# A change to a kernel

A Trainium2 kernel in raw Bass. Each change is traced through the code before it is run; then its result is given, and at the end why.

## The inputs

From the reference program:

~~~python
kernel_name = 'mk_audio_tower_d1_tok_audfeat1024_r4_fa134e'
~~~

The reference program's inputs, by name, type and shape:

~~~text
x: float32 [4, 512, 256]
L0_tok_general_token: float32 [1, 1, 256]
L0_tok_W_qkv: float32 [256, 768]
L0_tok_b_qkv: float32 [768]
L0_tok_W_proj: float32 [256, 256]
L0_tok_b_proj: float32 [256]
L0_tok_ln_g: float32 [256]
L0_tok_ln_b: float32 [256]
L0_attn_pos: float32 [511, 1, 256]
L0_attn_in_proj_weight: float32 [768, 256]
L0_attn_in_proj_bias: float32 [768]
L0_attn_pos_proj_weight: float32 [256, 256]
L0_attn_pos_proj_bias: float32 [256]
L0_attn_out_proj_weight: float32 [256, 256]
L0_attn_out_proj_bias: float32 [256]
L0_attn_r_w_bias: float32 [16, 16]
L0_attn_r_r_bias: float32 [16, 16]
L0_ffn_gate_w: float32 [32, 256]
L0_ffn_gate_bias: float32 [32]
L0_ffn_expert_gate: float32 [32, 128, 256]
L0_ffn_expert_up: float32 [32, 128, 256]
L0_ffn_expert_down: float32 [32, 256, 128]
L0_ffn_shared_gate: float32 [256, 256]
L0_ffn_shared_up: float32 [256, 256]
L0_ffn_shared_down: float32 [256, 256]
~~~

## The kernel

This version passes the check below. Parts that the changes do not touch are left out, as marked.

~~~python
from contextlib import ExitStack
import numpy as np
import concourse.bass as bass
from concourse import mybir
F32 = mybir.dt.float32
F32R = mybir.dt.float32r
ALU = mybir.AluOpType
ACT = mybir.ActivationFunctionType
AX_X = mybir.AxisListType.X
B, N, C, H = 4, 512, 256, 16
HD = C // H
L = N + 1
LP = 516
HALF = LP // 2
KC = C // 128
# ... lines 16 to 18 left out
CH = 103
QSIZE = [CH] * 4 + [LP - 4 * CH]
KSIZE = [CH] * 4 + [L - 4 * CH]
PAIRS = H // 2
# ... lines 23 to 29 left out
INNER = 128
UNITS = 4
# ... lines 32 to 36 left out
WU = 3 * KC * INNER
RING = 6
def f32(ap):
    return ap.bitcast(F32)
# ... lines 41 to 49 left out
def token_attention(nc, d, h0, early, early_loaded):
    with ExitStack() as ctx:
        def sb(name, shape, dt=F32):
            return ctx.enter_context(nc.sbuf_tensor("a_" + name, shape, dt))
        def sem(name):
            return ctx.enter_context(nc.semaphore("a_" + name))
        x = sb("x", [128, KC, B, LP])
        w_qk = early[:, 0:KC * 2 * PAIRS * 128].rearrange("p (k i n) -> p k i n", k=KC, i=2)
        w_v = sb("w_v", [128, KC, C])
        w_proj = sb("w_proj", [128, KC, C])
        cols = sb("cols", [128, 64])
        rows = sb("rows", [128, 2, C])
        ident = sb("ident", [128, 128])
        mean_all = sb("mean_all", [128, 128])
        B_QK, CB_QK, MASK, B_P, LN_G, LN_B, GT = 0, 16, 32, 34, 36, 38, 40
        whi = sb("whi", [128, KC, 2, PAIRS * 128], F32R)
        wlo = sb("wlo", [128, KC, 2, PAIRS * 128], F32R)
        vhi = sb("vhi", [128, KC, C], F32R)
# ... lines 68 to 81 left out
        ctok = sb("ctok", [CH, NCH, C])
        ctxt = sb("ctxt", [128, NCH, KC, CH])
        g = sb("g", [128, 32])
# ... lines 85 to 90 stand in the diff
        w_high = sem("w_high")
        w_low = sem("w_low")
        x_high = sem("x_high")
# ... lines 94 to 111 left out
        PRO = halves("P", 0, range(4)) + halves("M", 0, range(20)) + halves("N", 0, range(2))
# ... lines 113 to 143 left out
                pe.wait_ge(freed[u.slot], u.n)
        def span(half):
            return slice(half * HALF, half * HALF + HALF)
# ... lines 147 to 160 stand in the diff
                pool.wait_ge(k_zeroed, 1)
                nc.gpsimd.memset(f32(k_op[0:64, 1]), 0.0).then_inc(k_zeroed, 1)
                pool.wait_ge(k_zeroed, 2)
# ... lines 164 to 166 left out
            def _(pe):
                gp = ps_o[:, 0, :]
                pe.wait_ge(loaded, LOADED)
                for j in range(KC):
                    for k in range(KC):
                        m = nc.tensor.matmul(gp[:, j:j + 1], w_proj[:, k, 128 * j:128 * j + 128],
                                             cols[:, GT + k:GT + k + 1], start=k == 0, stop=k == KC - 1)
                m.then_inc(gt_pe, 1)
                pe.wait_ge(gt_dve, 1)
                for k in range(KC):
                    m = nc.tensor.matmul(gp[:, 2:3], mean_all[:], g[:, k:k + 1], start=k == 0, stop=k == KC - 1)
                m.then_inc(gt_pe, 1)
                pe.wait_ge(gt_dve, 3)
                for k in range(KC):
                    m = nc.tensor.matmul(gp[:, 3:4], mean_all[:], g[:, 4 + k:5 + k], start=k == 0, stop=k == KC - 1)
                m.then_inc(gt_pe, 1)
                def project(u, pair, qk, half):
                    fill_wait(pe, u)
                    c0 = pair * 128
                    split_matmul(nc, u.tile[:, 0:HALF],
                                 [(whi[:, k, qk, c0:c0 + 128], wlo[:, k, qk, c0:c0 + 128]) for k in range(KC)],
                                 [(xhi[:, k, span(half)], xlo[:, k, span(half)])
                                  for k in range(KC)]).then_inc(filled[u.slot], 1)
                def values(u, c):
                    fill_wait(pe, u)
                    ks = slice(c * CH, c * CH + KSIZE[c])
                    split_matmul(nc, u.tile[0:KSIZE[c], 0:C],
                                 [(xhi[:, k, ks], xlo[:, k, ks]) for k in range(KC)],
                                 [(vhi[:, k, :], vlo[:, k, :]) for k in range(KC)]).then_inc(filled[u.slot], 1)
# ... lines 196 to 203 left out
                def turn_max(u, pl, half):
                    fill_wait(pe, u)
                    for c in range(NCH):
                        lo, hi = c * CH, c * CH + QSIZE[c]
                        a, z = max(lo, half * HALF), min(hi, half * HALF + HALF)
                        if a < z:
                            m = nc.tensor.matmul(u.tile[:, a - half * HALF:z - half * HALF],
                                                 mcols[0:QSIZE[c], pl, c, :], ident[0:QSIZE[c], a - lo:z - lo],
# ... lines 212 to 219 left out
                def weigh_values(grp, c, piece, b, s, last):
                    half, quarter = piece // 2, piece % 2
                    a, z = quarter * (HALF // 2 + 1), HALF // 2 + 1 if quarter == 0 else HALF
                    for j in range(4):
                        consumed(pe, use("T", s, 4 * c + j, half, b, last))
                        m = nc.tensor.matmul(ps_o[32 * j:32 * j + 32, half, a:z],
                                             vaug[0:KSIZE[c], c, 4 * grp + j, :],
# ... lines 227 to 234 stand in the diff
                    for half in range(2):
                        project(pro("P", i, half), i // 2, i % 2, half)
                for i in range(4):
# ... lines 238 to 243 left out
                for i in range(2):
                    for half in range(2):
                        project(pro("N", i, half), 2, i, half)
                def batch(b, last):
                    for s in range(1, 5):
# ... lines 249 to 291 left out
                        for half, (c0, c1) in enumerate(((0, 4), (4, NCH))):
                            u = use("S", s, 0, half, b, last)
                            fill_wait(pe, u)
                            for c in range(c0, c1):
                                at = (c - c0) * 128
                                m = nc.tensor.transpose(u.tile[0:CH, at:at + 128], osb[:, c * CH:c * CH + CH], ident[:])
                            m.then_inc(filled[u.slot], 1)
                    pe.wait_ge(ctx_ready, b * 4 + 5)
                    for i, (c0, c1) in enumerate(TURNS):
                        u = use("C", 4, i, 0, b, last)
                        fill_wait(pe, u)
                        for c in range(c0, c1):
                            for k in range(KC):
                                at = ((c - c0) * KC + k) * 128
                                m = nc.tensor.transpose(u.tile[:, at:at + CH], ctok[:, c, k * 128:k * 128 + 128],
                                                        ident[0:CH, 0:CH])
                        m.then_inc(filled[u.slot], 1)
                    for i, (c0, c1) in enumerate(TURNS):
                        consumed(pe, use("C", 4, i, 0, b, last))
                        for c in range(c0, c1):
                            u = use("O", 4, c, 0, b, last)
                            fill_wait(pe, u)
                            for k in range(KC):
                                m = nc.tensor.matmul(u.tile[0:CH, 0:C], ctxt[:, c, k, :], w_proj[:, k, :],
                                                     start=k == 0, stop=k == KC - 1)
                            m.then_inc(filled[u.slot], 1)
                with pe.Fori(0, B - 1) as b:
                    batch(b, False)
                batch(B - 1, True)
# ... lines 321 to 331 stand in the diff
                def high_part(u, pair, qk):
                    act.wait_ge(filled[u.slot], u.n + 1)
                    cb = CB_QK + qk * PAIRS + pair
                    nc.scalar.activation(part[:, u.slot, :], u.tile[:, 0:HALF],
                                         ACT.Identity, bias=cols[:, cb:cb + 1],
                                         scale=cols[:, MASK + qk:MASK + qk + 1]).then_inc(part_ready, 1)
                act.wait_ge(gt_dve, 10)
# ... lines 339 to 342 left out
                for i in range(2):
                    for half in range(2):
                        high_part(pro("N", i, half), 2, i)
                def batch(b, last):
                    for s in range(1, 5):
# ... lines 348 to 362 left out
                        nc.scalar.activation(osb[:].rearrange("p (h n) -> p h n", h=2), ps_o[:, :, 0:HALF],
                                             ACT.Copy).then_inc(o_copied, 1)
# ... lines 365 to 368 left out
                    for i, (c0, c1) in enumerate(TURNS):
                        u = use("C", 4, i, 0, b, last)
                        act.wait_ge(filled[u.slot], u.n + 1)
# ... lines 372 to 377 stand in the diff
            @block.vector
            def _(dve):
                gp = ps_o[:, 0, :]
                def c_(i, n=1):
                    return cols[:, i:i + n]
                dve.sem_inc(ctx_ready, 1)
                dve.wait_ge(gt_pe, 1)
                nc.vector.tensor_tensor(g[:, 0:2], gp[:, 0:2], c_(B_P, 2), ALU.add).then_inc(gt_dve, 1)
                dve.wait_ge(gt_pe, 2)
                dve.wait_ge(gt_dve, 1)
                nc.vector.tensor_scalar(g[:, 2:4], g[:, 0:2], gp[:, 2:3], None, ALU.subtract).then_inc(gt_dve, 1)
                dve.wait_ge(gt_dve, 2)
                nc.vector.tensor_tensor(g[:, 4:6], g[:, 2:4], g[:, 2:4], ALU.mult).then_inc(gt_dve, 1)
                dve.wait_ge(gt_pe, 3)
                nc.vector.tensor_scalar(g[:, 7:8], gp[:, 3:4], EPS, None, ALU.add).then_inc(gt_dve, 1)
                dve.wait_ge(gt_act, 1)
                nc.vector.reciprocal(g[:, 9:10], g[:, 8:9]).then_inc(gt_dve, 1)
                dve.wait_ge(gt_dve, 5)
                nc.vector.scalar_tensor_tensor(g[:, 10:11], g[:, 9:10], g[:, 9:10], g[:, 7:8], ALU.mult,
                                               ALU.mult).then_inc(gt_dve, 1)
                dve.wait_ge(gt_dve, 6)
                nc.vector.tensor_scalar(g[:, 11:12], g[:, 10:11], -0.5, 1.5, ALU.mult, ALU.add).then_inc(gt_dve, 1)
                dve.wait_ge(gt_dve, 7)
                nc.vector.tensor_scalar(g[:, 12:14], g[:, 2:4], g[:, 9:10], g[:, 11:12], ALU.mult,
                                        ALU.mult).then_inc(gt_dve, 1)
                dve.wait_ge(gt_dve, 8)
                nc.vector.tensor_tensor(g[:, 14:16], g[:, 12:14], c_(LN_G, 2), ALU.mult).then_inc(gt_dve, 1)
# ... lines 405 to 417 stand in the diff
                                            f32(xhi[:]), ALU.subtract).then_inc(x_low, 1)
                def operand(u, pair, qk, half, n):
                    dve.wait_ge(part_ready, n + 1)
# ... lines 421 to 423 left out
                    for dst, lo, hi in parts:
                        m = nc.vector.scalar_tensor_tensor(dst, u.tile[lo:hi, 0:HALF], cols[lo:hi, cb:cb + 1],
                                                           f32(part[lo:hi, u.slot, :]), ALU.add, ALU.subtract)
# ... lines 427 to 434 left out
                def negate(n):
                    nc.vector.tensor_tensor(mx1[:], mx[:, :, :, 0], mx[:, :, :, 1], ALU.max).then_inc(max_done, 1)
                    dve.wait_ge(max_done, n + 1)
                    nc.vector.tensor_scalar(negm[:], mx1[:], -1.0, None, ALU.mult).then_inc(neg_done, 1)
# ... lines 439 to 443 left out
                    nc.vector.tensor_tensor(cols_of[:, :, :, :, 49], neg4, cols_of[:, :, :, :, 48],
                                            ALU.subtract).then_inc(mcols_ready, 1)
# ... lines 446 to 450 left out
                dve.wait_ge(zero_mx, 1)
                for i in range(20):
                    for half in range(2):
# ... lines 454 to 459 stand in the diff
                def batch(b, last):
                    for s in range(1, 5):
                        ahead = not (last and s == 4)
                        if s == 1:
                            for c in range(NCH):
                                u = use("V", s, c, 0, b, last)
                                dve.wait_ge(filled[u.slot], u.n + 1)
                                nc.vector.tensor_tensor(
                                    vaug[0:KSIZE[c], c, :, 0:HD],
                                    u.tile[0:KSIZE[c], 0:C].rearrange("p (h d) -> p h d", h=H),
                                    rows[0:KSIZE[c], 0, :].rearrange("p (h d) -> p h d", h=H),
                                    ALU.add).then_inc(freed[u.slot], 1)
                        for i in range(2):
                            for half in range(2):
# ... lines 474 to 476 left out
                                nc.vector.tensor_tensor(q, f32(q), u.tile[:, 0:HALF], ALU.add).then_inc(freed[u.slot], 1)
# ... lines 478 to 494 left out
                        for half, (c0, c1) in enumerate(((0, 4), (4, NCH))):
# ... lines 496 to 500 left out
                            nc.vector.tensor_tensor(
                                ctok[:, c0:c1, 64 * (s - 1):64 * s].rearrange("p c (j x) -> p c j x", j=4),
                                heads[:, :, :, 0:HD], rsum[:, c0:c1].unsqueeze(3).to_broadcast([CH, c1 - c0, 4, HD]),
                                ALU.mult).then_inc(freed[u.slot], 1)
                            consumed(dve, u)
                        dve.sem_inc(ctx_ready, 1)
                    for c in range(NCH):
                        u = use("O", 4, c, 0, b, last)
                        dve.wait_ge(filled[u.slot], u.n + 1)
                        nc.vector.tensor_tensor(h0[:, bass.ds(b * NCH + c, 1), :].rearrange("p t f -> p (t f)"),
                                                u.tile[0:CH, 0:C], rows[0:CH, 1, :],
                                                ALU.add).then_inc(freed[u.slot], 1)
# ... lines 513 to 515 left out
EARLY_PARTS = [("w_in", KC * QKVB), ("w_q", KC * C), ("w_pos", KC * C), ("w_out", KC * C), ("w_gate", KC * E),
               ("own", KC * REL * H), ("pos", KC * REL), ("small", 16), ("ident", 128)]
EARLY = sum(n for _, n in EARLY_PARTS)
def early_views(early):
    views, a = [], 0
    for name, n in EARLY_PARTS:
        v = early[:, a:a + n]
# ... lines 523 to 529 stand in the diff
        def sem(name):
            return ctx.enter_context(nc.semaphore("b_" + name))
        W2 = REL * H
        w_in, w_q, w_pos, w_out, w_gate, own, pos, small, ident = early_views(early)
# ... lines 534 to 571 left out
        rows_loaded = sem("rows_loaded")
# ... lines 573 to 577 left out
        bias_ready = sem("bias_ready")
# ... lines 579 to 626 left out
        def weighted_values(engine, p, t):
            return engine.tensor_tensor(
                prod[:, t, :, :].rearrange("p s (h e) -> p s h e", e=HD),
                sc[:, t, :].rearrange("p (s h) -> p s h", h=H).unsqueeze(3).to_broadcast([CH, B, H, HD]),
                tiles_of(p)[:, :, 2 * C:3 * C].rearrange("p s (h e) -> p s h e", e=HD), ALU.mult)
        def tiles_of(p):
            return buffer(p)[:, 0:B * QKVB].rearrange("p (t f) -> p t f", t=B)
        with nc.Block() as block:
            @block.sync
# ... lines 636 to 641 stand in the diff
                    for b in range(B):
                        m = nc.tensor.transpose(tb[:, k, b * CH:(b + 1) * CH], xn[:, b, 128 * k:128 * k + 128],
                                                ident[0:CH, 0:CH])
# ... lines 645 to 660 left out
                pe.wait_ge(early_loaded, 16)
# ... lines 662 to 671 left out
                for k in range(KC):
                    m = nc.tensor.matmul(xb[:, 1, W2 * 2:W2 * 3], qrr_all[:, k, :], pblk[:, k, :],
                                         start=k == 0, stop=k == KC - 1)
# ... lines 675 to 684 stand in the diff
                    def turn_output(b):
                        n = c * B + b
                        pe.wait_ge(ctx_ready, n + 1 + 1)
                        pe.wait_ge(c_copied, n - 1 + 2)
                        pe.wait_ge(lg_read, c + 1)
                        for k in range(KC):
                            m = nc.tensor.transpose(xb[:, b % 2, k * 128:k * 128 + CH],
                                                    ctx_t[:, b, 128 * k:128 * k + 128], ident[0:CH, 0:CH])
# ... lines 693 to 743 left out
            def _(pool):
                P = nc.gpsimd
                pool.wait_ge(rows_loaded, ROWS)
                pool.wait_ge(early_loaded, 16)
                P.tensor_scalar(ones2[:], ident[0:2, :], 0.0, 1.0, ALU.mult, ALU.add)
                P.tensor_tensor(in_rows[:, 0, 0:C], in_rows[:, 0, 0:C], in_rows[:, 1, 0:C], ALU.add).then_inc(bias_ready, 1)
                for i, (a, z) in enumerate(((0, 3 * C), (3 * C, QKVB))):
# ... lines 751 to 753 left out
                    else:
                        pool.wait_ge(bias_ready, 1)
                    P.tensor_copy(parts, row).then_inc(bias_ready, 1)
                    pool.wait_ge(bias_ready, 4 * i + 2)
                    P.tensor_tensor(row, row, f32(parts), ALU.subtract).then_inc(bias_ready, 1)
                    pool.wait_ge(bias_ready, 4 * i + 3)
                    P.tensor_scalar(row, row, pick[:, 1:2], None, ALU.mult)
                    P.tensor_scalar(parts, f32(parts), pick[:, 0:1], None, ALU.mult).then_inc(bias_ready, 1)
                    pool.wait_ge(bias_ready, 4 * i + 4)
                    P.tensor_tensor(parts, f32(parts), row, ALU.add).then_inc(bias_ready, 1)
                def chunk(c, p, ahead):
# ... lines 765 to 767 left out
                    for t in (1, 2, 3):
                        nc.gpsimd.tensor_tensor(prod[:, t, :, :], qk[:, t, 0:C].unsqueeze(1).to_broadcast([CH, B, C]),
                                                qk[:, :, C:2 * C], ALU.mult).then_inc(qk_done, 1)
                    hb = of_chunk(h0[:], c)
                    nc.gpsimd.tensor_tensor(hb, hb, out_row[0:CH, :].unsqueeze(1).to_broadcast([CH, B, C]),
                                            ALU.add).then_inc(h_bias, 1)
# ... lines 774 to 778 left out
            def _(act):
                act.wait_ge(early_loaded, 16)
# ... lines 781 to 785 left out
                nc.scalar.activation(ghi[:], w_gate, ACT.Copy).then_inc(setup_act, 1)
                def high(c):
                    for k in range(KC):
                        act.wait_ge(turned, c * KC + k + 1)
                        nc.scalar.activation(hT[:, k, :], tb[:, k, 0:BLKP], ACT.Copy).then_inc(hi_ready, 1)
# ... lines 791 to 798 left out
                def store_projection(k, p, b):
                    act.wait_ge(qkv_full, k * B + b + 1)
                    nc.scalar.activation(tiles_of(p)[:, b, :], pq[b % 2][0:CH].rearrange("p i n -> p (i n)")[:, 0:QKVB],
                                         ACT.Copy).then_inc(qkv_read, 1)
# ... lines 803 to 817 left out
                def chunk(c, p, ahead):
                    for b in range(B):
# ... lines 820 to 822 left out
                        nc.scalar.activation(cT[:, b % 2, :, :],
                                             xb[:, b % 2, 0:256].rearrange("p (k n) -> p k n", k=KC)[:, :, 0:CH],
                                             ACT.Copy).then_inc(c_copied, 1)
# ... lines 826 to 839 left out
                    for k in range(KC):
                        act.wait_ge(x2_turned, c * KC + k + 1)
                        nc.scalar.activation(xT[:, k, :], xb[:, k, 0:BLKP], ACT.Copy).then_inc(x2hi, 1)
# ... lines 843 to 864 left out
                    nc.scalar.activation(lgT[0:E, :], xb[0:E, 0, 0:BLKP], ACT.Copy).then_inc(lgT_read, 1)
# ... lines 866 to 868 left out
                    nc.scalar.activation(of_chunk(lg[:], c), xb[0:CH, 1, :].rearrange("p (b e) -> p b e", b=B)[:, :, 0:E],
                                         ACT.Copy).then_inc(lg_read, 1)
# ... lines 871 to 873 left out
            def _(dve):
# ... lines 875 to 902 left out
                dve.wait_ge(early_loaded, 16)
# ... lines 904 to 920 left out
                dve.wait_ge(rows_loaded, ROWS)
# ... lines 922 to 927 left out
                def low(c):
                    for k in range(KC):
                        dve.wait_ge(hi_ready, c * KC + k + 1)
                        V.tensor_tensor(hTl[:, k, :], tb[:, k, 0:BLKP], f32(hT[:, k, :]),
                                        ALU.subtract).then_inc(lo_ready, 1)
# ... lines 933 to 939 left out
                V.tensor_tensor(glo[:], w_gate, f32(ghi[:]), ALU.subtract).then_inc(rel_ready, 1)
# ... lines 941 to 946 left out
                def scores(c, p, do):
# ... lines 948 to 957 left out
                    V.tensor_tensor(by_head, by_head, over_s, ALU.subtract).then_inc(shifted, 1)
# ... lines 959 to 962 left out
                def chunk(c, p, ahead):
# ... lines 964 to 970 left out
                    step(V.tensor_tensor(m2[:], sc[:, :, 0:2 * H], sc[:, :, 2 * H:4 * H], ALU.add))
                    step(V.tensor_tensor(m1[:], m2[:, :, 0:H], m2[:, :, H:2 * H], ALU.add))
                    step(V.reciprocal(m1[:], m1[:]))
                    V.tensor_tensor(by_head, by_head, over_s, ALU.mult).then_inc(p_ready, 1)
                    dve.wait_ge(p_ready, c + 1)
                    for t in range(B):
# ... lines 977 to 980 left out
                        step(V.tensor_tensor(prod[:, t, 0:2, :], prod[:, t, 0:2, :], prod[:, t, 2:4, :], ALU.add))
                        V.tensor_tensor(ctx_t[:, t, :], prod[:, t, 0, :], prod[:, t, 1, :], ALU.add).then_inc(ctx_ready, 1)
# ... lines 983 to 985 left out
                    for b in range(B):
                        t = b * NCH + c
                        dve.wait_ge(out_full, c * B + b + 1 + 2)
                        V.tensor_tensor(hs[:, b, :], pq[b // 2][0:CH, b % 2, 0:C],
                                        h0[:, bass.ds(t, 1), :].rearrange("p t f -> p (t f)"), ALU.add).then_inc(h_done, 1)
# ... lines 991 to 1002 left out
                    for k in range(KC):
                        dve.wait_ge(x2hi, c * KC + k + 1)
                        V.tensor_tensor(xTl[:, k, :], xb[:, k, 0:BLKP], f32(xT[:, k, :]),
# ... lines 1006 to 1012 stand in the diff
        def sem(name):
            return ctx.enter_context(nc.semaphore("e_" + name))
        stage = sb("stage", [128, 2, UNITS * WU])
        wh = sb("wh", [128, 2, UNITS * WU], F32R)
        wl = sb("wl", [128, 2, UNITS * WU], F32R)
        sel_in = early[0:2 * E, :].rearrange("p (e n) -> p e n", e=E)
# ... lines 1019 to 1025 stand in the diff
            a = h0[:].rearrange("p t n -> p (t n)")[:, used[0]:used[0] + n]
            used[0] += n
            if len(shape) == 3:
                return a.rearrange("p (t g e) -> p t g e", t=shape[0], g=shape[1])
            return a.rearrange("p (t e) -> p t e", t=shape[0])
        choice, masked, left = (area(TILES, E) for _ in range(3))
        top = area(TILES, TOPK)
        big, small = (area(TILES * EGROUPS, GE // 2) for _ in range(2))
# ... lines 1034 to 1039 stand in the diff
        hv = sb("hv", [128, 2, BLKP])
        hh = sb("hh", [128, 2, BLKP], F32R)
        hl = sb("hl", [128, 2, BLKP], F32R)
        ps = [[ctx.enter_context(nc.psum_tensor(f"e_{n}{i}", [128, 512], F32)) for n in ("g", "u", "w")]
              for i in range(2)]
        ps_y = [ctx.enter_context(nc.psum_tensor(f"e_y{i}", [128, 512], F32)) for i in range(KC)]
        sel_loaded = sem("sel_loaded")
        sel_ready = sem("sel_ready")
        rows_loaded = sem("rows_loaded")
        scored = sem("scored")
# ... lines 1050 to 1053 left out
        w_loaded = [sem("w_loaded0"), sem("w_loaded1")]
        w_high = sem("w_high")
        w_low = sem("w_low")
# ... lines 1057 to 1068 left out
        with nc.Block() as block:
            def yv(nb):
                return y[:].rearrange("p k t n -> p k (t n)")[:, :, bass.ds(nb * BLKP, BLKP)]
# ... lines 1072 to 1082 stand in the diff
                with sp.Fori(0, NB) as nb:
                    sp.wait_ge(y_added, (G - 1) * NB + nb + 2)
                    sp.dma_start(out.rearrange("(k p) n -> p k n", k=KC)[:, :, bass.ds(nb * BLKP, BLKP)],
                                 yv(nb)).then_inc(stored, 16)
                sp.wait_ge(stored, NB * 16)
            def xv(x, k, nb):
                return x[:, k].rearrange("p t n -> p (t n)")[:, bass.ds(nb * BLKP, BLKP)]
            def weights(slot, u, kind, k):
                a = u * WU + kind * KC * INNER + k * INNER
                return wh[:, slot, a:a + INNER], wl[:, slot, a:a + INNER]
            @block.gpsimd
            def _(pool):
                def split_weights(i, a, z):
                    pool.wait_ge(w_high, i + 1)
                    s = i % 2
                    return nc.gpsimd.tensor_tensor(wl[:, s, a:z], stage[:, s, a:z], f32(wh[:, s, a:z]), ALU.subtract)
                PART = UNITS * WU // 8
                for n in range(NB * groups[0][0]):
                    if 1 <= n <= 8:
                        m = split_weights(1, (n - 1) * PART, n * PART)
                        if n == 8:
                            m.then_inc(w_low, 1)
                    pool.wait_ge(high_done, n + 1)
                    nc.gpsimd.tensor_tensor(hl[:, n % 2, :], hv[:, n % 2, :], f32(hh[:, n % 2, :]),
                                            ALU.subtract).then_inc(low_done, 1)
                for i in range(2, G):
                    split_weights(i, 0, UNITS * WU).then_inc(w_low, 1)
            @block.tensor
            def _(pe):
                def up(i, u, nb, n):
# ... lines 1113 to 1115 left out
                    xs = [(xv(xh, k, nb), xv(xl, k, nb)) for k in range(KC)]
# ... lines 1117 to 1133 left out
                def turn_route():
                    pe.wait_ge(sel_ready, 1)
                    pe.wait_ge(rows_loaded, 32)
                    pe.wait_ge(routed, 1)
                    for t in range(TILES):
# ... lines 1139 to 1145 stand in the diff
                pe.sem_inc(down_done, 2)
                pe.wait_ge(w_low, 1)
                for u in range(2):
                    up(0, u, 0, u)
                for i, (U, _) in enumerate(groups):
                    def block_of(nb, nxt):
                        for u in range(U):
# ... lines 1153 to 1157 left out
                            elif nxt < G:
                                if u == U - 2:
                                    pe.wait_ge(w_low, nxt + 1)
# ... lines 1161 to 1168 left out
            def _(act):
                def store_route():
                    for k in range(TILES // 4):
# ... lines 1172 to 1181 stand in the diff
                def silu(slot, n):
# ... lines 1183 to 1188 stand in the diff
                        for u in range(U):
                            n = nb * U + base[i] + u
                            if before_last and u == U - 1:
# ... lines 1192 to 1196 left out
                            nc.scalar.activation(hh[:, u % 2, :], hv[:, u % 2, :], ACT.Copy).then_inc(high_done, 1)
                    block_of(0, False)
                    if i == 0:
# ... lines 1200 to 1202 left out
                        nc.scalar.activation(sel[:], sel_in, ACT.Copy).then_inc(sel_ready, 1)
# ... lines 1204 to 1206 left out
                        continue
# ... lines 1208 to 1213 left out
            def _(dve):
# ... lines 1215 to 1218 left out
                def multiply(shared, slot, n, first=False):
# ... lines 1220 to 1222 left out
                    if shared:
                        V.tensor_tensor(hv[:, slot, :], sg[:, slot, :], ps[slot][1][:, 0:BLKP],
                                        ALU.mult).then_inc(h_ready, 1)
                        return
                    V.tensor_tensor(su[:, slot, :], sg[:, slot, :], ps[slot][1][:, 0:BLKP],
                                    ALU.mult).then_inc(mul_done, 1)
                    dve.wait_ge(mul_done, n + 1 - base[1])
                    V.tensor_tensor(hv[:, slot, :], su[:, slot, :], ps[slot][2][:, 0:BLKP],
                                    ALU.mult).then_inc(h_ready, 1)
# ... lines 1232 to 1242 left out
                def group_sums():
                    dve.wait_ge(scored, 1)
                    dve.wait_ge(rows_loaded, 32)
# ... lines 1246 to 1250 left out
                    for half in (2, 1):
                        b0, b1 = big[:, :, 0:half], big[:, :, half:2 * half]
# ... lines 1253 to 1259 left out
                def group_ranks():
                    link(V.memset(rank, 0.0))
                    for i in range(1, EGROUPS):
                        link(V.tensor_tensor(beat[:, :, 0:EGROUPS - i], gs[:, :, 0:EGROUPS - i], gs[:, :, i:EGROUPS],
                                             ALU.is_ge))
                        link(V.tensor_tensor(rank[:, :, i:EGROUPS], rank[:, :, i:EGROUPS], beat[:, :, 0:EGROUPS - i],
                                             ALU.add))
                        link(V.tensor_scalar(beat[:, :, 0:EGROUPS - i], beat[:, :, 0:EGROUPS - i], -1.0, 1.0,
                                             ALU.mult, ALU.add))
                        link(V.tensor_tensor(rank[:, :, 0:EGROUPS - i], rank[:, :, 0:EGROUPS - i],
                                             beat[:, :, 0:EGROUPS - i], ALU.add))
                def mask_groups():
                    link(V.tensor_scalar(beat, rank, KGROUPS - 0.5, None, ALU.is_lt))
                    link(V.tensor_tensor(masked.rearrange("p t (g e) -> p (t g) e", e=GE),
                                         choice.rearrange("p t (g e) -> p (t g) e", e=GE),
                                         beat.rearrange("p t g -> p (t g)").unsqueeze(2).to_broadcast(
                                             [CH, TILES * EGROUPS, GE]), ALU.mult))
# ... lines 1277 to 1284 left out
                def chosen_sums():
                    link(V.tensor_tensor(left, left, masked, ALU.not_equal))
                    link(V.tensor_tensor(left, left, lg[:], ALU.mult))
                    link(V.tensor_reduce(gsum[:, :, 0:1], left, AX_X, ALU.add))
                def weigh():
                    link(V.tensor_scalar(gsum[:, :, 0:1], gsum[:, :, 0:1], 1e-20, None, ALU.add))
                    link(V.reciprocal(gsum[:, :, 1:2], gsum[:, :, 0:1]))
                    link(V.tensor_tensor(left, left, gsum[:, :, 1:2].to_broadcast([CH, TILES, E]), ALU.mult))
                    link(V.tensor_scalar(left, left, ROUTED_SCALING, None, ALU.mult))
                def split_route():
                    link(V.tensor_copy(whi_r[:], left))
                    V.tensor_copy(w64[:, :, 0:E], f32(whi_r[:]))
                    V.tensor_tensor(w64[:, :, E:2 * E], left, f32(whi_r[:]), ALU.subtract).then_inc(routed, 1)
# ... lines 1298 to 1304 stand in the diff
                    def block_of(nb, end):
                        for u in range(U):
                            n = nb * U + base[i] + u
# ... lines 1308 to 1311 left out
                            if i == 0:
                                if n in router:
                                    router[n]()
                                continue
                            dve.wait_ge(high_done, n + 1)
                            V.tensor_tensor(hl[:, u % 2, :], hv[:, u % 2, :], f32(hh[:, u % 2, :]),
                                            ALU.subtract).then_inc(low_done, 1)
# ... lines 1319 to 1326 left out
def build(nc, d, out):
    with ExitStack() as ctx:
        def sb(name, shape, dt=F32):
            return ctx.enter_context(nc.sbuf_tensor(name, shape, dt))
# ... lines 1331 to 1343 stand in the diff
    from concourse import mybir as _mybir
    from concourse.bass_utils import run_bass_kernel_spmd as _run
    v = {k: _np.asarray(a) for k, a in inputs.items()}
# ... lines 1347 to 1355 left out
    xt = v["x"].transpose(2, 0, 1)
    xt = _np.concatenate([xt, xt[:, :, 0:LP - N]], axis=2)
    a["xt"] = xt.reshape(KC, 128, B, LP).transpose(1, 0, 2, 3)
# ... lines 1359 to 1371 left out
    a["w_qk"] = fold(wqk.reshape(C, -1)).reshape(128, KC, 2, PAIRS * 128)
    a["w_v"] = fold(wqkv[:, 2 * C:])
    a["w_proj"] = fold(v["L0_tok_W_proj"])
    cols = _np.zeros((128, 64), dt)
    cols[:, 0:16] = bqk.reshape(16, 128).T
    cols[:, 16:32] = mbqk.reshape(16, 128).T
    cols[:, 32:34] = mask.reshape(128, 2)
# ... lines 1379 to 1432 left out
~~~

## The check

Each version is built for the chip and then run in the instruction-level simulator with its race detector on. The run must end, and the outputs must be finite and agree with the reference within bounds. A version can fail by a data race, a semaphore race, a deadlock, NaN or inf, wrong values, a read of memory that it has not written, or a refusal by the build. The simulator fills memory that was never written with NaN and refuses most reads of bytes that still belong to an earlier tile.

## Change 1, to the kernel above

~~~diff
--- before.py
+++ after.py
@@ -85,6 +85,10 @@
         ring = [ctx.enter_context(nc.psum_tensor(f"a_ring{i}", [128, 512], F32)) for i in range(RING)]
         ps_o = ctx.enter_context(nc.psum_tensor("a_ps_o", [128, 2, 512], F32))
         loaded = sem("loaded")
+        w_loaded = [sem("wq_loaded"), sem("wk_loaded")]
+        v_loaded = sem("v_loaded")
+        x_loaded = sem("x_loaded")
+        others_loaded = sem("others_loaded")
         gt_pe = sem("gt_pe")
         gt_dve = sem("gt_dve")
         gt_act = sem("gt_act")
@@ -147,14 +151,18 @@
         with nc.Block() as block:
             @block.sync
             def _(sp):
-                for dst, src in ((x, d["xt"]), (w_proj, d["w_proj"]), (cols, d["cols"]), (rows, d["rows"]),
-                                 (ident, d["ident"]), (mean_all, d["mean_all"]),
-                                 (w_qk, d["w_qk"]), (w_v, d["w_v"])):
+                for dst, src in ((w_proj, d["w_proj"]), (cols, d["cols"]), (ident, d["ident"]),
+                                 (mean_all, d["mean_all"]), (rows, d["rows"])):
                     sp.dma_start(dst[:], src).then_inc(loaded, 16)
-                sp.wait_ge(w_high, 1)
-                sp.wait_ge(w_low, 1)
+                for i in range(2):
+                    sp.dma_start(w_qk[:, :, i], d["w_qk"][:, :, i]).then_inc(w_loaded[i], 16)
+                sp.dma_start(w_v[:], d["w_v"]).then_inc(v_loaded, 16)
+                sp.dma_start(x[:, :, 0], d["xt"][:, :, 0]).then_inc(x_loaded, 16)
+                sp.dma_start(x[:, :, 1:B], d["xt"][:, :, 1:B]).then_inc(others_loaded, 16)
+                sp.wait_ge(w_high, 2)
+                sp.wait_ge(w_low, 2)
                 sp.dma_start(early[:, 0:EARLY], d["early"]).then_inc(early_loaded, 16)
-            LOADED = 128
+            LOADED = 5 * 16
             @block.gpsimd
             def _(pool):
                 nc.gpsimd.memset(f32(k_op[64:128, 0]), 0.0).then_inc(k_zeroed, 1)
@@ -227,8 +235,8 @@
                                              probs[0:KSIZE[c], (4 * c + j) % 8, half * HALF + a:half * HALF + z],
                                              start=c == 0 and quarter == 0, stop=c == NCH - 1 and quarter == 1)
                     return m
-                pe.wait_ge(w_high, 2)
-                pe.wait_ge(w_low, 2)
+                pe.wait_ge(w_high, 3)
+                pe.wait_ge(w_low, 3)
                 pe.wait_ge(x_high, 1)
                 pe.wait_ge(x_low, 1)
                 for i in range(4):
@@ -321,11 +329,13 @@
             @block.scalar
             def _(act):
                 act.sem_inc(o_copied, 1)
-                act.wait_ge(loaded, LOADED)
-                nc.scalar.activation(whi[:], w_qk[:], ACT.Copy).then_inc(w_high, 1)
-                nc.scalar.activation(vhi[:], w_v[:], ACT.Copy).then_inc(w_high, 1)
                 act.wait_ge(gt_dve, 4)
                 nc.scalar.activation(g[:, 8:9], g[:, 7:8], ACT.Sqrt).then_inc(gt_act, 1)
+                for i in range(2):
+                    act.wait_ge(w_loaded[i], 16)
+                    nc.scalar.activation(whi[:, :, i], w_qk[:, :, i], ACT.Copy).then_inc(w_high, 1)
+                act.wait_ge(v_loaded, 16)
+                nc.scalar.activation(vhi[:], w_v[:], ACT.Copy).then_inc(w_high, 1)
                 def split_x(b):
                     nc.scalar.activation(xhi[:], x[:, :, bass.ds(b, 1), :].rearrange("p k b n -> p k (b n)"),
                                          ACT.Copy).then_inc(x_high, 1)
@@ -372,6 +382,7 @@
                         nc.scalar.activation(ctxt[:, c0:c1].rearrange("p c k n -> p (c k) n"),
                                              u.tile[:].rearrange("p (c n) -> p c n", n=128)[:, 0:(c1 - c0) * KC, 0:CH],
                                              ACT.Copy).then_inc(freed[u.slot], 1)
+                act.wait_ge(gt_dve, 11)
                 with act.Fori(0, B - 1) as b:
                     batch(b, False)
                 batch(B - 1, True)
@@ -405,13 +416,18 @@
                 dve.wait_ge(gt_dve, 9)
                 nc.vector.tensor_tensor(g[:, 16:18], g[:, 14:16], c_(LN_B, 2), ALU.add).then_inc(gt_x, 1)
                 dve.wait_ge(gt_x, 1)
-                for k in range(KC):
-                    m = nc.vector.tensor_scalar(x[:, k, :, N], ident[:, 0:B], 0.0, g[:, 16 + k:17 + k],
-                                                ALU.mult, ALU.add)
-                m.then_inc(gt_dve, 1)
-                dve.wait_ge(w_high, 2)
-                nc.vector.tensor_tensor(wlo[:], w_qk[:], f32(whi[:]), ALU.subtract).then_inc(w_low, 1)
+                for i in range(2):
+                    dve.wait_ge(w_high, i + 1)
+                    nc.vector.tensor_tensor(wlo[:, :, i], w_qk[:, :, i], f32(whi[:, :, i]), ALU.subtract).then_inc(w_low, 1)
+                dve.wait_ge(w_high, 3)
                 nc.vector.tensor_tensor(vlo[:], w_v[:], f32(vhi[:]), ALU.subtract).then_inc(w_low, 1)
+                def general_column(b0, b1):
+                    for k in range(KC):
+                        m = nc.vector.tensor_scalar(x[:, k, b0:b1, N], ident[:, b0:b1], 0.0, g[:, 16 + k:17 + k],
+                                                    ALU.mult, ALU.add)
+                    m.then_inc(gt_dve, 1)
+                dve.wait_ge(x_loaded, 16)
+                general_column(0, 1)
                 def split_x(b):
                     dve.wait_ge(x_high, b + 1)
                     nc.vector.tensor_tensor(xlo[:], x[:, :, bass.ds(b, 1), :].rearrange("p k b n -> p k (b n)"),
@@ -454,6 +470,8 @@
                         maxima(pro("M", i, half), i, half)
                 dve.wait_ge(zeroed, 2)
                 negate(0)
+                dve.wait_ge(others_loaded, 16)
+                general_column(1, B)
                 for i in range(2):
                     for half in range(2):
                         operand(pro("N", i, half), 2, i, half, 8 + 2 * i + half)
@@ -523,7 +541,7 @@
         a += n
         views.append(v if name in ("small", "ident") else v.rearrange("p (k n) -> p k n", k=KC))
     return views
-def relative_attention(nc, d, h0, early, early_loaded, y, xh, xl, lg):
+def relative_attention(nc, d, h0, early, early_loaded, y, xh, xl, lg, shared_w, shared_loaded):
     with ExitStack() as ctx:
         def sb(name, shape, dt=F32):
             return ctx.enter_context(nc.sbuf_tensor("b_" + name, shape, dt))
@@ -636,6 +654,7 @@
             def _(sp):
                 for dst, name in ((in_rows, "in_rows"), (out_row, "out_row"), (pick, "pick")):
                     sp.dma_start(dst[:], d[name]).then_inc(rows_loaded, 16)
+                sp.dma_start(shared_w[:], d["w_exp"][0, :, 0:2 * WU]).then_inc(shared_loaded, 16)
             @block.tensor
             def _(pe):
                 def turn(k, c):
@@ -675,10 +694,11 @@
                 m.then_inc(setup_pe, 1)
                 pe.wait_ge(setup_act, 1)
                 pe.wait_ge(rel_ready, 3)
-                pe.wait_ge(bias_ready, 9)
                 for k in range(2):
                     turn_chunk(k)
                     pe.wait_ge(lo_ready, k * KC + KC + 1)
+                    if k == 0:
+                        pe.wait_ge(bias_ready, 9)
                     for b in range(B):
                         project(k, b)
                 def chunk(c, p, ahead):
@@ -1006,7 +1026,7 @@
                                         ALU.subtract).then_inc(x2lo, 1)
                     assert steps[0] == STEPS or not more
                 chunks(dve, chunk)
-def experts(nc, d, h0, early, lg, y, xh, xl, out):
+def experts(nc, d, h0, early, lg, shared_w, shared_loaded, y, xh, xl, out):
     with ExitStack() as ctx:
         def sb(name, shape, dt=F32):
             return ctx.enter_context(nc.sbuf_tensor("e_" + name, shape, dt))
@@ -1019,7 +1039,6 @@
         sel = sb("sel", [2 * E, E, 128], F32R)
         route = sb("route", [2 * E, TP], F32R)
         gate_row = sb("gate_row", [128, E])
-        ident = sb("ident", [128, 128])
         used = [0]
         def area(*shape):
             n = int(np.prod(shape))
@@ -1034,6 +1053,7 @@
         gs, beat, rank = (area(TILES, EGROUPS) for _ in range(3))
         gsum = area(TILES, 2)
         w64 = area(TILES, 2 * E)
+        ident = area(1, CH).rearrange("p t e -> p (t e)")
         whi_r = sb("whi_r", [CH, TILES, E], F32R)
         sg = sb("sg", [128, 2, BLKP])
         su = sb("su", [128, 2, BLKP])
@@ -1072,11 +1092,13 @@
             @block.sync
             def _(sp):
                 for i, (n, _) in enumerate(groups):
+                    if i == 0:
+                        continue
                     if i == 1:
                         sp.dma_start(gate_row[:], d["gate_row"]).then_inc(rows_loaded, 16)
-                        sp.dma_start(ident[:], d["ident"]).then_inc(rows_loaded, 16)
+                        sp.dma_start(ident, d["ident"][0:CH, 0:CH]).then_inc(rows_loaded, 16)
                         sp.dma_start(sel_in, d["sel"]).then_inc(sel_loaded, 16)
-                    if i >= 2:
+                    if i >= 3:
                         sp.wait_ge(w_high, i - 1)
                         sp.wait_ge(w_low, i - 1)
                     sp.dma_start(stage[:, i % 2, 0:n * WU], d["w_exp"][i, :, 0:n * WU]).then_inc(w_loaded[i % 2], 16)
@@ -1139,7 +1161,7 @@
                         if t % 4 == 0 and t >= 8:
                             pe.wait_ge(w_stored, t // 4 - 1)
                         m = nc.tensor.transpose(ps[t // 4 % 2][2][0:2 * E, t % 4 * CH:t % 4 * CH + CH], w64[:, t, :],
-                                                ident[0:CH, 0:CH])
+                                                ident)
                         if t % 4 == 3:
                             m.then_inc(w_turned, 1)
                     pe.wait_ge(w_stored, TILES // 4)
@@ -1172,10 +1194,13 @@
                         act.wait_ge(w_turned, k + 1)
                         nc.scalar.activation(route[:, k * BLKP:(k + 1) * BLKP], ps[k % 2][2][0:2 * E, 0:BLKP],
                                              ACT.Copy).then_inc(w_stored, 1)
-                nc.scalar.activation(lg[:], lg[:], ACT.Sigmoid).then_inc(scored, 1)
                 def split_weights(i):
                     n = groups[i][0]
-                    act.wait_ge(w_loaded[i % 2], 16 * (i // 2 + 1))
+                    if i == 0:
+                        act.wait_ge(shared_loaded, 16)
+                        nc.scalar.activation(wh[:, 0, 0:n * WU], shared_w[:], ACT.Copy).then_inc(w_high, 1)
+                        return
+                    act.wait_ge(w_loaded[i % 2], 16 * ((i + 1) // 2))
                     if i >= 2:
                         act.wait_ge(down_done, base[i - 1] + 2)
                     nc.scalar.activation(wh[:, i % 2, 0:n * WU], stage[:, i % 2, 0:n * WU], ACT.Copy).then_inc(w_high, 1)
@@ -1183,6 +1208,7 @@
                     act.wait_ge(up_full, n + 1)
                     nc.scalar.activation(sg[:, slot, :], ps[slot][0][:, 0:BLKP], ACT.Silu).then_inc(silu_done, 1)
                 split_weights(0)
+                nc.scalar.activation(lg[:], lg[:], ACT.Sigmoid).then_inc(scored, 1)
                 silu(0, 0)
                 for i, (U, _) in enumerate(groups):
                     def block_of(nb, final, before_last=None):
@@ -1298,7 +1324,7 @@
                 router = {1: group_ranks, 2: mask_groups, 3: largest, 4: replace, 5: chosen_sums, 6: weigh, 7: split_route}
                 dve.wait_ge(w_high, 1)
                 n0 = groups[0][0] * WU
-                V.tensor_tensor(wl[:, 0, 0:n0], stage[:, 0, 0:n0], f32(wh[:, 0, 0:n0]), ALU.subtract).then_inc(w_low, 1)
+                V.tensor_tensor(wl[:, 0, 0:n0], shared_w[:], f32(wh[:, 0, 0:n0]), ALU.subtract).then_inc(w_low, 1)
                 group_sums()
                 multiply(True, 0, 0, first=True)
                 for i, (U, e0) in enumerate(groups):
@@ -1331,13 +1357,15 @@
         h0 = sb("h0", [CH, TILES, C])
         early = sb("early", [128, 4096])
         early_loaded = ctx.enter_context(nc.semaphore("early_loaded"))
+        shared_loaded = ctx.enter_context(nc.semaphore("shared_loaded"))
         token_attention(nc, d, h0, early, early_loaded)
         lg = sb("lg", [CH, TILES, E])
+        shared_w = sb("shared_w", [128, 2 * WU])
         y = sb("y", [128, KC, TILES, CH])
         xh = sb("xh", [128, KC, TILES, CH], F32R)
         xl = sb("xl", [128, KC, TILES, CH], F32R)
-        relative_attention(nc, d, h0, early, early_loaded, y, xh, xl, lg)
-        experts(nc, d, h0, early, lg, y, xh, xl, out)
+        relative_attention(nc, d, h0, early, early_loaded, y, xh, xl, lg, shared_w, shared_loaded)
+        experts(nc, d, h0, early, lg, shared_w, shared_loaded, y, xh, xl, out)
 def kernel(**inputs):
     import numpy as _np
     import concourse.bacc as _bacc
~~~

### Trace

1. The hunks in order.
   - Token semaphores: `w_loaded[0..1]`, `v_loaded`, `x_loaded`, `others_loaded` are new.
   - Token sync queue: one `loaded` group of 8 DMAs becomes 5 (`LOADED = 80`), plus separate DMAs for w_qk halves, w_v, x batch 0 and x batches 1..3. The `early` DMA waits for `w_high`/`w_low` 2.
   - PE waits for 3 and 3 instead of 2 and 2.
   - ACT: the `loaded` wait goes, Sqrt comes first, and whi is made in two halves. A wait `gt_dve >= 11` is added before the batch loop.
   - DVE: wlo in halves, then vlo. `general_column` is split into batch 0 and batches 1..3.
   - Relative attention: DMA of `shared_w`; PE's `bias_ready` wait moves after `turn_chunk(0)`.
   - Experts: group 0 comes from `shared_w`, `ident` moves into h0, and stage waits, `w_loaded` counts and the Sigmoid position change.
   - Build: `shared_w` [128, 1536] and `shared_loaded` are added.

2. `loaded`: w_proj, cols, ident, mean_all and rows give 5 × 16 = 80. PE's `pe.wait_ge(loaded, LOADED)` takes the full total, so no partial count can meet it. ACT loses its own `loaded` wait, yet later reads `cols`. Is it ordered? ACT first waits for `gt_dve` 4, which follows `gt_pe` 3, which follows PE's wait. DVE reads cols, rows and ident only after `gt_pe` 1. Both are ordered through PE.

3. The `gt_dve` count. Add 1, subtract 2, mult 3, EPS 4, reciprocal 5, scalar_tensor_tensor 6, tensor_scalar 7, 12:14 is 8, LN_G is 9; LN_B goes to `gt_x`. `general_column(0, 1)` gives 10 and `general_column(1, B)` gives 11. ACT's old wait for 10 now means batch 0's column, and the new wait for 11 means the rest. The numbers fit.

4. Could Sqrt first on ACT make a cycle? ACT waits for `gt_dve` 4. That needs `gt_pe` 3, whose matmuls need only `loaded` and `gt_dve` 1 and 3. DVE then needs `gt_act` 1, which Sqrt gives. Only afterwards does DVE wait for `w_high`, which ACT raises after its DMA waits. There is no cycle.

5. w_qk. ACT at i=0 waits `w_loaded[0]` 16 and converts (`w_high` 1); i=1 gives 2; w_v after `v_loaded` gives 3. DVE waits `w_high` 1, 2, 3 and reads the same slices, giving `w_low` 1, 2, 3. w_qk lies in `early`, 2·2·8·128 = 4096 columns, so the `early` DMA overwrites it. That DMA waits `w_high` 2 and `w_low` 2: both readers of both halves have finished. PE needs vhi and vlo too and waits for 3 and 3.

6. x. DVE waits `x_loaded` and writes column N = 512 of batch 0. ACT's left-out lines follow `gt_dve` 10 and hold the first split. The batches 1..3 DMA touches other bytes. DVE waits `others_loaded` before `general_column(1, B)`, so the DMA cannot overwrite the general column. ACT enters the loop after 11, and DVE's own split waits for `x_high`. g[:, 16:18] is read after `gt_x` 1.

7. Can `act.wait_ge(gt_dve, 11)` hang? DVE reaches 11 after the 40 maxima and `negate(0)`. Those need the M fills from PE, and the operands need ACT's parts, which ACT produces before the wait. The N high parts also precede it: they need PE fills into slots that DVE's maxima free, and these come before 11. DVE's N operands come after 11 but ACT does not wait for them there. No cycle is visible in the printed lines.

8. Relative attention. `shared_w` lands with its own semaphore, so the `rows_loaded` total is unchanged. Its bytes are outside both later contexts because build allocates it. The moved `bias_ready` wait stands before `project(0, 0)`; `turn` reads xn and ident only. The body of `turn_chunk` is left out, but `turn` and the low/high halves as printed take no bias row.

9. Experts, stage slots. Group 0 is skipped. i=1 loads slot 1, i=2 loads slot 0 with no wait: who reads stage slot 0 before? ACT's group 0 now reads `shared_w[:]`, and so does DVE's wl, so nobody does. i=3 waits `w_high` 2 and `w_low` 2, meaning group 1 is split, before refilling slot 1. `16 * ((i + 1) // 2)`: i=1 is 16 on semaphore 1, i=2 is 16 on semaphore 0, i=3 is 32, i=4 is 32. These equal the loads issued, and a second load on one semaphore starts only after the first was consumed.

10. `shared_w` readers. ACT waits `shared_loaded` 16 before converting; DVE waits `w_high` 1 first. Width: `shared_w` is 2 · WU wide and is copied into `wh[:, 0, 0:n * WU]`, so n is likely 2, and 2·768 = 1536 agrees on both sides. Sigmoid after the split still precedes `scored`, which DVE awaits in `group_sums`; the preceding DVE steps need only `w_high` 1.

11. `ident` in h0. E = 32 follows from 4096 = E·128 in `sel_in`. Areas: 3·640 + 640 for big and small + 1280 for w64 + 40 is 3880. The `half in (2, 1)` loop makes GE//2 four, so EGROUPS is 4 and gs, beat, rank take 240. With top at most 640 the sum is 4760, and 103 more is 4863, under 5120. The region is disjoint from the others. PE waits `rows_loaded` 32, two DMAs, before the transpose, and the operand is [103, 103] for w64's 103 partitions.

12. Space in experts, bytes per partition: h0 20480, early 16384, lg 2560, shared_w 6144, y/xh/xl 49440, stage/wh/wl 73728, sel 16384, route 8240, gate_row 128, whi_r 2560, sg/su/hv/hh/hl 16480. The sum is 212528, against about 212,800: the Trainium skill gives 224 − 16, about 208 KiB, as usable on trn2. It fits by about 300 bytes; the old 512-byte `ident` would not have fitted. Small padding of route changes 16 bytes. Relative attention also carries the extra 6144 bytes, and its total cannot be formed from the printed lines.

13. Weighing. No printed line yields a race, a hang or a wrong count. The riskiest new access is the x load for batches 1..3 beside the general column and the later splits; `dve.wait_ge(others_loaded, 16)` and `act.wait_ge(gt_dve, 11)` close it. What remains open is space, where the margin is thin but positive in experts and unknown in relative attention. The forecast is that the version passes.

Verdict before the run: it passes the check (chance of passing: 84 in 100).

### Result

The version passed the check.

## Why change 1 passed

A near version failed with a semaphore race:

~~~text
SemaphoreRace: Activation (I-3680) waits for semaphore $103 a_w_loaded >= 16, which can be met by SP (I-57) (incremented it to 16) and also by SP (I-58) (incremented it to 32): on hardware the wait may pass after either.
~~~

From that version to this one:

~~~diff
--- before.py
+++ after.py
@@ -86,5 +86,5 @@
         ps_o = ctx.enter_context(nc.psum_tensor("a_ps_o", [128, 2, 512], F32))
         loaded = sem("loaded")
-        w_loaded = sem("w_loaded")
+        w_loaded = [sem("wq_loaded"), sem("wk_loaded")]
         v_loaded = sem("v_loaded")
         x_loaded = sem("x_loaded")
@@ -156,5 +156,5 @@
                     sp.dma_start(dst[:], src).then_inc(loaded, 16)
                 for i in range(2):
-                    sp.dma_start(w_qk[:, :, i], d["w_qk"][:, :, i]).then_inc(w_loaded, 16)
+                    sp.dma_start(w_qk[:, :, i], d["w_qk"][:, :, i]).then_inc(w_loaded[i], 16)
                 sp.dma_start(w_v[:], d["w_v"]).then_inc(v_loaded, 16)
                 sp.dma_start(x[:, :, 0], d["xt"][:, :, 0]).then_inc(x_loaded, 16)
@@ -333,5 +333,5 @@
                 nc.scalar.activation(g[:, 8:9], g[:, 7:8], ACT.Sqrt).then_inc(gt_act, 1)
                 for i in range(2):
-                    act.wait_ge(w_loaded, 16 * (i + 1))
+                    act.wait_ge(w_loaded[i], 16)
                     nc.scalar.activation(whi[:, :, i], w_qk[:, :, i], ACT.Copy).then_inc(w_high, 1)
                 act.wait_ge(v_loaded, 16)
~~~

The load could most easily break where one bulk wait becomes two. Previously eight DMAs shared `loaded`, and the readers waited only for the full 128, which fewer than all eight cannot reach. Now ACT can convert `whi[:, :, 0]` once the first half of w_qk has landed, while the second half may still be in flight.

What keeps this right is `w_loaded = [sem("wq_loaded"), sem("wk_loaded")]`, with `.then_inc(w_loaded[i], 16)` and `act.wait_ge(w_loaded[i], 16)`. Each semaphore has one DMA and one waited total.

The near version incremented one `w_loaded` from both DMAs and waited for `16 * (i + 1)`. Its message names that wait, `a_w_loaded >= 16`, as one that SP I-57 or I-58 can meet. In the printed lines only the DMAs of the two loop trips increment that semaphore, to 16 and 32, and only the wait of `i = 0` asks for 16.

The deciding rule is in the Trainium skill's page on DMA: DMAs from one issuing engine do not complete in order, and a wait below the total of two in-flight DMAs can pass on the later one's increments. The message states the same for hardware. ACT could then copy a q half that has not landed.

`loaded` is still shared by five DMAs, but is waited for only at 80, the sum of all five.

The trace in hindsight. Step 5 followed the deciding lines: one semaphore per half, each waited for at 16. It did not say why two semaphores are needed, and step 13 named the x load of batches 1 to 3 as the riskiest access instead. Step 2 did state the rule for `loaded`, that no partial count can meet the full total.

The sums recount: 4096 columns for w_qk, at most 4863 columns of 5120 in h0, 212528 bytes against about 212,800.

Some steps rest on unprinted values: the route size and block width in step 12, the size of group 0 in step 10, the body of `turn_chunk` in step 8 and the slot order in step 7. The pass settles the space doubt in relative attention and the hang doubt for the builder and simulator only.

To carry over. When a bulk load waited for at its full total is split so that a reader can start on a part, check that each part still in flight together with another has its own semaphore, since a partial count on a shared one does not say which DMA landed.
